# A change to a kernel

A Trainium2 kernel in Tile. Each change is traced through the code before it is run; then its result is given, and at the end why.

## The inputs

The reference program's inputs, by name, type and shape:

~~~text
L0_attn_hidden_states: float32 [8, 256, 128]
L0_attn_Wq: float32 [256, 128]
L0_attn_Wk: float32 [256, 128]
L0_attn_Wv: float32 [1024, 128]
L0_attn_Wo: float32 [128, 1024]
L0_attn_g_weight: float32 [64]
L0_ffn_gate_w: float32 [2, 128]
L0_ffn_w1: float32 [2, 128, 512]
L0_ffn_b1: float32 [2, 512]
L0_ffn_w2: float32 [2, 512, 128]
L0_ffn_b2: float32 [2, 128]
L0_ffn_sw1: float32 [128, 512]
L0_ffn_sb1: float32 [512]
L0_ffn_sw2: float32 [512, 128]
L0_ffn_sb2: float32 [128]
L1_attn_W_qkv: float32 [128, 384]
L1_attn_W_o: float32 [128, 128]
L1_ffn_Wg: float32 [8, 128]
L1_ffn_W1: float32 [8, 256, 128]
L1_ffn_W2: float32 [8, 256, 128]
L1_ffn_W3: float32 [8, 128, 256]
~~~

## The kernel

This version passes the check below. Parts that the changes do not touch are left out, as marked.

~~~python
import math
from contextlib import ExitStack
import numpy as np
import concourse.bass as bass
import concourse.tile as tile
from concourse import mybir
from concourse.masks import make_identity
from concourse._compat import with_exitstack
F32 = mybir.dt.float32
BF16 = mybir.dt.bfloat16
I32 = mybir.dt.int32
AF = mybir.ActivationFunctionType
ALU = mybir.AluOpType
AX = mybir.AxisListType
P = 128
B, T, D = 8, 256, 128
NT = B * T // P
TG = 4
NG = NT // TG
GW = TG * P
NH = 16
FD = 16
HD = 64
DH = 8
HID = 512
E, F = 8, 256
NFC = E * F // P
SN = 2 * TG + E - 1
SW = D + 2
SC = 3 * P
# ... lines 31 to 34 left out
S_GW, S_WG, S_B1, S_G = 0, 2, 10, 22
C_COS, C_SIN, C_M2, C_M4, C_TRI, C_TWO, C_SEL, C_ONE, C_LOW, C_FULL, C_TILE, C_DEST, C_END = 0, 256, 512, 514, 518, 582, 614, 742, 746, 748, 752, 767, 775
# ... lines 37 to 83 left out
):
# ... lines 85 to 87 left out
    cpool = ctx.enter_context(tc.tile_pool(name="const", bufs=1))
    xpool = ctx.enter_context(tc.tile_pool(name="x", bufs=6))
    gpool = ctx.enter_context(tc.tile_pool(name="group", bufs=2))
    hpool = ctx.enter_context(tc.tile_pool(name="hidden", bufs=4))
    spool = ctx.enter_context(tc.tile_pool(name="stat", bufs=4))
# ... lines 93 to 95 left out
    wpool = layer0.enter_context(tc.tile_pool(name="work", bufs=3))
    lpool = layer0.enter_context(tc.tile_pool(name="layer0", bufs=2))
# ... lines 98 to 102 left out
    def bank(name):
        f = turns.pop(0)
        turns.append(f)
        return f(name)
# ... lines 107 to 122 left out
    cst = load(consts, C_END, "cst", nc.gpsimd)
    wv_sb = load(wv, 1024, "wv", nc.scalar, lpool)
    sml = load(small, 23, "sml", nc.gpsimd)
    wo_raw = hpool.tile([P, 8 * D], F32, tag="hid", name="wo_raw")
    nc.scalar.dma_start(wo_raw, wo)
    xs = {0: load_x(0)}
    for g in range(1, NG):
        xts[g] = load_xt(g)
        xs[g] = load_x(g)
    w1_sb = load(w1, 3 * HID, "w1", nc.sync, w0pool)
    w2_sb = load(w2, 3 * HID, "w2", nc.sync, w0pool)
    b2_sb = load(b2, D, "b2", nc.gpsimd)
# ... lines 135 to 137 left out
    ident = cpool.tile([P, P], F32, tag="ident", name="ident")
# ... lines 139 to 142 left out
        t = wpool.tile([P, SC], F32, tag="at", name=name)
# ... lines 144 to 163 left out
    before = cpool.tile([P, P], BF16, tag="before", name="before")
# ... lines 165 to 176 left out
    slots = [
        dram.tile([SN * P, SW], F32, tag=f"slots{g}", name=f"slots{g}") for g in range(NG)
    ]
    answers = [
        dram.tile([2 * GW, D], F32, tag=f"answers{g}", name=f"answers{g}") for g in range(NG)
    ]
    empty = cpool.tile([P, SW], F32, tag="empty", name="empty")
    nc.gpsimd.memset(empty, 0.0)
    nc.gpsimd.memset(empty[:, D + 1 : D + 2], 1e6)
    for t in slots:
        nc.sync.dma_start(
            t.rearrange("(t p) w -> p t w", p=P),
            empty.unsqueeze(1).broadcast_to([P, SN, SW]),
# ... lines 190 to 197 left out
    wo_sb = lpool.tile([P, 8, D], F32, tag="wo", name="wo_sb", bufs=1)
    nc.vector.tensor_scalar_mul(
        wo_sb.rearrange("p c d -> p (c d)"), wo_raw, sml[:, S_G : S_G + 1]
    )
# ... lines 202 to 214 stand in the diff
            nc.tensor.transpose(pt[:, t * P : (t + 1) * P], src[:, t, :], ident)
        if dst is None:
            dst = gpool.tile([P, GW], F32, tag="xT", name=f"xT_{name}")
        if eng is nc.scalar:
            nc.scalar.copy(dst, pt)
        else:
# ... lines 221 to 238 stand in the diff
                mv[:, t, 0:1],
                rs[:, t : t + 1],
                ALU.subtract,
                ALU.mult,
            )
        return y
    SQ_SCALE = 0.25 * math.sqrt(0.5)
    def attention0():
        two = cst[:, C_TWO : C_TWO + 32]
        sel = cst[:, C_SEL : C_SEL + P]
        xsum = spool.tile([P, B], F32, tag="xsum", name="xsum", bufs=1)
        vsum = spool.tile([P, 8, B], F32, tag="vsum", name="vsum", bufs=1)
# ... lines 251 to 256 left out
        def project(g):
            xT = xts[g]
            qTs[g] = lpool.tile([P, 2, GW], F32, tag="qT", name=f"qT_{g}")
            kTs[g] = gpool.tile([P, 4, GW], F32, tag="kT", name=f"kT_{g}")
            vs[g] = [
                hpool.tile([P, 2, NH * HD], F32, tag="hid", name=f"v_{g}_{s}") for s in range(2)
            ]
            def queries(f):
                pq = bank(f"pq_{g}_{f}")
                nc.tensor.matmul(
                    pq, wqk_sb[:, f * P : (f + 1) * P], xT, start=True, stop=True
                )
                nc.scalar.copy(qTs[g][:, f, :], pq)
            def keys(f):
                pk = bank(f"pk_{g}_{f}")
                nc.tensor.matmul(
                    pk, wqk_sb[:, (2 + f) * P : (3 + f) * P], xT, start=True, stop=True
                )
                for j in range(2):
                    nc.vector.tensor_scalar_mul(
                        kTs[g][:, 2 * f + j, :], pk, cst[:, C_M2 + j : C_M2 + j + 1]
                    )
            def values(t, hf):
                pv = bank(f"pv_{g}_{t}_{hf}")
                w = slice(hf * 512, (hf + 1) * 512)
                nc.tensor.matmul(
                    pv, xT[:, t * P : (t + 1) * P], wv_sb[:, w], start=True, stop=True
                )
                nc.scalar.copy(vs[g][t // 2][:, t % 2, w], pv)
            out = []
            for hf in range(2):
                out += [(queries, hf), (keys, hf), (values, 0, hf), (values, 1, hf)]
            out += [(values, t, hf) for hf in range(2) for t in (2, 3)]
# ... lines 290 to 310 left out
        def scores(n):
            b, f, j = n // 4, n // 2 % 2, n % 2
            g, c = b // 2, (b % 2) * T
            qT, kT = qTs[g], kTs[g]
            ps = ps_q.tile([P, 4, 512], F32, tag="q", name=f"s_{n}")
# ... lines 316 to 332 left out
            at = wpool.tile([P, 4, SC], F32, tag="at", name=f"at_{n}")
# ... lines 334 to 343 left out
        def attend0(n):
            b, s = n // 4, n % 4
            at, v = ats.pop(n), vs[b // 2][b % 2]
# ... lines 347 to 380 left out
        def norms(b):
# ... lines 382 to 388 left out
            sd = spool.tile([P, 16, 2], F32, tag="sdr", name=f"sdr_{b}")
            nc.scalar.activation(
# ... lines 391 to 393 left out
                bias=eps_rms,
                scale=1.0 / HD,
# ... lines 396 to 398 left out
            rs = lpool.tile([P, 512], F32, tag="rs", name=f"rs_{b}", bufs=1)
            nc.vector.transpose(rs, rt)
            rs0[b] = rs
        def spread(b):
            rows = dram.tile([2, 4, 512], F32, tag="norms", name=f"nr_{b}", bufs=2)
            t = lpool.tile([P, 4, 512], F32, tag="bc", name=f"bc_{b}")
            for j in range(2):
                nc.sync.dma_start(rows[j], rs0[b][j:P:32, :])
            for j in range(2):
                nc.sync.dma_start(
                    t[j * HD : (j + 1) * HD], rows[j : j + 1].broadcast_to([HD, 4, 512])
                )
            for s in range(4):
                rs0[b, s] = t[:, s, :]
        def scaled(b, s):
            if b == B - 1:
                pb = bank(f"pbc_{b}{s}")
                r = slice(32 * s, 32 * s + 32)
                nc.tensor.matmul(pb, sel[r, :], rs0[b][r, :], start=True, stop=True)
            else:
                pb = rs0[b, s]
            yn = ys.pop(4 * b + s)
            nc.vector.tensor_mul(yn, yn, pb)
            ys[b, s] = yn.rearrange("p (c t) -> p c t", c=2)
        def outputs(b, q):
            g, t = b // 2, 2 * (b % 2) + q
            if q == 0:
                pys[b] = bank(f"po_{b}")
# ... lines 427 to 435 left out
            if t == 0:
                rs0["r", g] = gpool.tile([P, TG, D], F32, tag="r", name=f"r0_{g}")
            r = rs0["r", g]
            nc.vector.tensor_add(r[:, t, :], po, xs[g][:, t, :])
            if t == TG - 1:
                xs[g] = layernorm(r, f"a{g}")
        def drain():
            t = [hpool.tile([P, 4, GW], F32, tag="hid", name=f"f0_{i}") for i in range(2)]
            at = {"x0T": t[0][:, 0, :], "x1T": t[0][:, 1, :]}
            ring = [t[0][:, 2, :], t[0][:, 3, :], t[1][:, 0, :], t[1][:, 1, :]]
            used, ps = {"hq": 0, "ps": 0}, []
            def buf(name, _):
                if name in at:
                    return at[name]
                used["hq"] += 1
                return ring[used["hq"] % 4]
            def pbank(_):
                if not ps:
# ... lines 454 to 460 stand in the diff
            f(*a)
        sums()
# ... lines 463 to 474 stand in the diff
            if n == n_steps - 2:
                first0 = drain()
                work += first0[:1]
            if n == n_steps - 1:
                work += first0[1:2]
            if n == n_steps:
                work += first0[2:]
            for b in range(B):
                k = n - 5 - 4 * b
                if k == 0:
                    norms(b)
                    if b < B - 1:
                        spread(b)
                if b < B - 1:
# ... lines 489 to 492 left out
                            scaled(b, s)
                else:
                    if k in (1, 2):
                        scaled(b, 2 * k - 2)
# ... lines 497 to 503 stand in the diff
        def split():
            pd = bank(f"pd_{g}")
            nc.tensor.matmul(pd, gdiff, got["x"], start=True, stop=True)
            got[0] = buf("x0T", g)
            nc.vector.scalar_tensor_tensor(
                got[0], pd, 0.0, got["x"], ALU.is_ge, ALU.mult
            )
            got[1] = buf("x1T", g)
            nc.gpsimd.tensor_sub(got[1], got["x"], got[0])
        def up(n):
            k = (8 + n) % 12
            ph = pbank(f"ph_{g}_{n}")
            nc.tensor.matmul(
                ph,
                w1_sb[:, k * P : (k + 1) * P],
                got[("x", 0, 1)[n // 4]],
                start=True,
                stop=True,
# ... lines 522 to 528 stand in the diff
        def down(n):
            k = (8 + n) % 12
            if n == 0:
                got["o"] = obank(f"pf_{g}")
            nc.tensor.matmul(
                got["o"],
                w2_sb[:, k * P : (k + 1) * P],
                hq.pop(n),
# ... lines 537 to 539 left out
        def back():
            got["y"] = buf("hq", f"{g}_y")
            nc.scalar.activation(got["y"], got["o"], AF.Identity, bias=b2col)
        def ended():
            pt = pbank(f"pb_{g}")
# ... lines 545 to 566 stand in the diff
            [P, GW], F32, tag=name, name=f"{name}_{g}", bufs=3 if name == "hq" else 1
        )
    def o_bank(name):
        return ps_o.tile([P, 512], F32, tag="o", name=name)
# ... lines 571 to 573 left out
        return ps_q.tile([P, 2, 512], F32, tag="q", name=name)[:, 0, :]
    def mid_done():
        nonlocal mpool
        mid_pools.close()
# ... lines 578 to 587 stand in the diff
            lpool.tile([P, 2, P], F32, tag=f"mx{i}", name=f"mx{i}", bufs=1) for i in range(2)
        ]
        for t in maxima:
            nc.gpsimd.memset(t, 0.0)
        vaug = []
        for i in range(2):
            t = lpool.tile([P, TG, NH, 32], F32, tag=f"vaug{i}", name=f"vaug{i}", bufs=1)
            nc.gpsimd.memset(t, 1.0)
            vaug.append(t)
        rows = [slice(32 * i, 32 * i + 32) for i in range(4)]
        def pairs(name):
            return [
                ps_q.tile([P, 2, 512], F32, tag="q", name=f"{name}_{h}") for h in range(2)
            ]
        def inputs(g):
            rot = {}
            def turn():
                rot["x"] = transposed(xs[g], f"b{g}", nc.scalar)
                qT = lpool.tile([P, 2, GW], F32, tag="rq", name=f"rq_{g}")
# ... lines 607 to 613 stand in the diff
                    pq, w[:, n * P : (n + 1) * P], rot["x"], start=True, stop=True
                )
                t = lpool.tile([P, 2, T], F32, tag="part", name=f"part_{g}_{n}{part}")
                nc.vector.scalar_tensor_tensor(
# ... lines 618 to 620 left out
                    cst[:, tab : tab + T].unsqueeze(1).broadcast_to([P, 2, T]),
                    ALU.mult,
                    ALU.mult,
                )
                rot[n, part] = t
                if part == 1:
                    full = lpool.tile([P, GW], F32, tag="rk", name=f"rk_{g}_{n}", bufs=1)
# ... lines 628 to 645 stand in the diff
                    nc.tensor.matmul(
                        pv[:, t * P : (t + 1) * P],
                        rot["x"][:, t * P : (t + 1) * P],
                        wqkv_sb[:, 2 * P : 3 * P],
                        start=True,
                        stop=True,
                    )
                nc.scalar.copy(
# ... lines 654 to 665 stand in the diff
            ps = pairs(f"sa_{b}{part}")
            js = slice(0, 4) if part == 0 else slice(2 * part - 2, 2 * part)
            n_low = (3, 2, 1)[part]
            q = slice(c, c + P) if part == 0 else slice(c + P, c + T)
            k = slice(c, c + P) if part == 0 else slice(c, c + T)
            for i, r in enumerate(rows):
                o = ps[i // 2][:, i % 2, :]
                nc.tensor.matmul(
                    o.rearrange("p (j k) -> p j k", j=js.stop - js.start)[:, :n_low, :],
                    qT[r, 0, q],
                    kT[r, js.start : js.start + n_low, k],
# ... lines 677 to 679 left out
            for i, r in enumerate(rows):
                if part == 1:
                    break
                o = ps[i // 2][:, i % 2, :]
                nc.tensor.matmul(
                    o.rearrange("p (j k) -> p j k", j=js.stop - js.start)[:, n_low, :],
                    qT[r, 1, q],
                    kT[r, 3, k],
# ... lines 688 to 690 left out
            for i in range(4):
                o = ps[i // 2][:, i % 2, :]
# ... lines 693 to 703 left out
            for h in range(2):
                nc.vector.tensor_reduce(
                    mx[:, 2 * h : 2 * h + 2, 3 * js.start : 3 * js.stop - 2 : 3],
                    ps[h].rearrange("p i (j k) -> p i j k", j=js.stop - js.start),
# ... lines 708 to 711 left out
        def turn_maxima(b):
            pt = bank(f"pmx_{b}")
            for q in range(2):
                nc.tensor.transpose(pt[:, q * P : (q + 1) * P], maxima[b % 2][:, q, :], ident)
            qT, c = state[b // 2][0], (b % 2) * T
            qms[b] = lpool.tile([P, 2, T], F32, tag="qm", name=f"qm_{b}")
            for j, rows_free in enumerate((low, high)):
# ... lines 719 to 726 left out
        def weights(b, part):
            kT = state[b // 2][1]
            c = (b % 2) * T
            ps = pairs(f"sb_{b}{part}")
# ... lines 731 to 760 left out
        def attend1(b, j):
# ... lines 762 to 779 left out
            if jj == 1:
                nc.scalar.copy(ysb[b][:, 2 * jp : 2 * jp + 2, :], pa)
        def turned(b, q):
            pt = bank(f"pyt_{b}{q}")
            for j in range(4):
                nc.tensor.transpose(
                    pt[:, j * P : (j + 1) * P], ysb[b][:, j, q * P : (q + 1) * P], ident
                )
            heads = pt.rearrange("p (n r) -> p n r", r=32)
            den = spool.tile([P, NH, 1], F32, tag="den", name=f"den_{b}{q}")
            nc.vector.reciprocal(den, heads[:, :, DH : DH + 1])
            if q == 0:
                aug[b] = lpool.tile([P, 2, D], F32, tag="y1", name=f"y1_{b}")
            nc.vector.tensor_mul(
                aug[b][:, q, :].rearrange("p (n d) -> p n d", d=DH),
                heads[:, :, 0:DH],
                den.broadcast_to([P, NH, DH]),
            )
        def back1(b):
            y = aug.pop(b)
            pt = bank(f"pyu_{b}")
            for q in range(2):
                nc.tensor.transpose(pt[:, q * P : (q + 1) * P], y[:, q, :], ident)
            yTs[b] = lpool.tile([P, T], F32, tag="y1T", name=f"y1T_{b}")
            nc.scalar.copy(yTs[b], pt[:, :T])
        def ended1(b):
            g, s = b // 2, b % 2
            yT = yTs.pop(b)
            po = bank(f"pz_{b}")
# ... lines 809 to 816 left out
            if s == 0:
                rs[g] = gpool.tile([P, TG, D], F32, tag="r", name=f"r2_{g}")
            nc.vector.tensor_add(
                rs[g][:, 2 * s : 2 * s + 2, :],
                po[:, : 2 * P].rearrange("p (q d) -> p q d", q=2),
# ... lines 822 to 845 stand in the diff
                    out=slots[g],
                    out_offset=bass.IndirectOffsetOnAxis(
                        ap=slot_is[g][:, t, r : r + 1], axis=0
                    ),
                    in_=pay[r][:, t, :],
                    in_offset=None,
# ... lines 852 to 872 stand in the diff
            if s == LATE:
                turns.extend([a_bank, q_bank, q_bank])
            if 0 <= b < B:
                if k == 0:
                    turn_maxima(b)
            if k % 2 == 0 and 0 <= b + 1 < B:
                largest(b + 1, k // 2)
            if k % 2 == 1 and 0 <= b < B:
                weights(b, k // 2)
            for f, *a in fixed.pop(s, ()):
# ... lines 883 to 892 stand in the diff
                n = 6
            for _ in range(min(n, len(queue))):
                f, *a = queue.pop(0)
                if f is not None:
                    f(*a)
# ... lines 898 to 911 stand in the diff
                nc.tensor.matmul(
                    pg[:, E * t : E * (t + 1)],
                    got["xT"][:, t * P : (t + 1) * P],
                    sml[:, S_WG : S_WG + E],
# ... lines 916 to 926 stand in the diff
        other = s.unsqueeze(2).broadcast_to(shape)
        own = s.unsqueeze(3).broadcast_to(shape)
        gt = spool.tile(shape, F32, tag="gt", name=f"gt_{g}", bufs=1)
        nc.vector.tensor_tensor(gt, other, own, ALU.is_gt)
        ge = spool.tile(shape, F32, tag="ge", name=f"ge_{g}", bufs=1)
        nc.vector.tensor_tensor(ge, other, own, ALU.is_ge)
        ge_f = ge.rearrange("p t a b -> p t (a b)")
        nc.vector.tensor_mul(
            ge_f,
            ge_f,
            cst[:, C_TRI : C_TRI + E * E].unsqueeze(1).broadcast_to([P, TG, E * E]),
        )
# ... lines 939 to 944 stand in the diff
        ex = spool.tile([P, TG, E], F32, tag="ex", name=f"ex_{g}")
        nc.scalar.activation(ex, s, AF.Exp)
        num = spool.tile([P, TG, E], F32, tag="num", name=f"num_{g}")
        nc.vector.scalar_tensor_tensor(num, rank, 2.0, ex, ALU.is_lt, ALU.mult)
        den = spool.tile([P, TG, 1], F32, tag="gden", name=f"gden_{g}")
        nc.vector.tensor_reduce(den, num, AX.X, ALU.add)
        rec = spool.tile([P, TG, 1], F32, tag="grec", name=f"grec_{g}")
# ... lines 952 to 963 stand in the diff
            nc.vector.tensor_reduce(pay[n][:, :, D : D + 1], w[:, :, n, :], AX.X, ALU.add)
# ... lines 965 to 972 stand in the diff
        nc.tensor.matmul(
            pc[:, : E * (n + 1)],
            before,
            chosen.rearrange("p t e -> p (t e)"),
# ... lines 977 to 979 left out
        for t in range(n):
            nc.tensor.matmul(
                pcv[:, t + 1 :, :],
                ones_bf,
                chosen[:, t : t + 1, :].broadcast_to([P, n - t, E]),
# ... lines 985 to 990 stand in the diff
        nc.vector.tensor_tensor(
            q,
            cnt[:, n, :].unsqueeze(2).broadcast_to([P, E, n]),
            cst[:, C_FULL : C_FULL + n].unsqueeze(1).broadcast_to([P, E, n]),
            ALU.is_gt,
        )
        tiles = spool.tile([P, E], F32, tag="tiles", name=f"tiles_{g}", bufs=1)
        nc.vector.tensor_reduce(tiles, q, AX.X, ALU.add)
        w = spool.tile([P, E, E], F32, tag="cw", name=f"cw_{g}", bufs=1)
        nc.vector.tensor_tensor(
            w,
            tiles.unsqueeze(1).broadcast_to([P, E, E]),
            cst[:, C_TRI : C_TRI + E * E].rearrange("p (a b) -> p a b", a=E),
            ALU.mult,
        )
        base = spool.tile([P, E], F32, tag="base", name=f"base_{g}", bufs=1)
        nc.vector.tensor_reduce(base, w, AX.X, ALU.add)
        place = spool.tile([P, n, E], F32, tag="place", name=f"place_{g}", bufs=1)
        nc.vector.scalar_tensor_tensor(
            place,
            base.unsqueeze(1).broadcast_to([P, n, E]),
            float(P),
            cnt[:, 0:n, :],
            ALU.mult,
            ALU.add,
        )
        pick2 = spool.tile([P, n, 2, E], F32, tag="pick2", name=f"pick2_{g}", bufs=1)
        nc.vector.tensor_tensor(
            pick2, ranked, place.unsqueeze(2).broadcast_to([P, n, 2, E]), ALU.mult
        )
        slot = spool.tile([P, n, 2], F32, tag="slot", name=f"slot_{g}", bufs=1)
        nc.vector.tensor_reduce(slot, pick2, AX.X, ALU.add)
        slot_i = spool.tile([P, n, 2], I32, tag="slot_i", name=f"slot_i_{g}", bufs=2)
        nc.vector.tensor_copy(slot_i, slot)
        nc.vector.tensor_add(base, base, tiles)
        u = spool.tile([P, SN, E], F32, tag="cu", name=f"cu_{g}", bufs=1)
        nc.vector.tensor_tensor(
            u,
            base.unsqueeze(1).broadcast_to([P, SN, E]),
            cst[:, C_TILE : C_TILE + SN].unsqueeze(2).broadcast_to([P, SN, E]),
            ALU.is_le,
        )
        nets = spool.tile([P, SN], F32, tag="nets", name=f"nets_{g}", bufs=1)
        nc.vector.tensor_reduce(nets, u, AX.X, ALU.add)
        nets_i = spool.tile([P, SN], I32, tag="nets_i", name=f"nets_i_{g}", bufs=3)
        nc.vector.tensor_scalar_min(nets_i, nets, float(E - 1))
        return slot_i, nets_i
# ... lines 1038 to 1044 stand in the diff
        def fetch(c):
            k = min(TG, SN - c * TG)
            xg[c] = mpool.tile([P, TG, SW], F32, tag="xg", name=f"xg_{g}{c}", bufs=3)
            nc.sync.dma_start(
                xg[c][:, :k, :],
                slots[g][c * GW : c * GW + k * P, :].rearrange("(t p) w -> p t w", p=P),
            )
        def turn_in(c):
            k = min(TG, SN - c * TG)
            pt = bank(f"px_{g}{c}")
# ... lines 1055 to 1061 stand in the diff
            nc.gpsimd.tensor_copy(di[c][:, :k], xg[c][:, :k, D + 1])
            if c + 2 < n_chunks:
                fetch(c + 2)
        def up(i):
            net[i] = nc.values_load(
                nets_i[0:1, i : i + 1],
# ... lines 1068 to 1070 left out
                skip_runtime_bounds_check_because="a count of at most 8, and no more than 7",
            )
            ph = bank(f"pg_{g}{i}")
            nc.tensor.matmul(
                ph,
                xT[i // TG][:, (i % TG) * P : (i % TG + 1) * P],
                e12_sb[:, bass.ds(net[i], 1), :].rearrange("p e f -> p (e f)"),
# ... lines 1078 to 1098 stand in the diff
            )
        def down(m):
            k = min(2, SN - 2 * m)
            po = bank(f"pd1_{g}{m}")
            yg = mpool.tile([P, 2, D], F32, tag="yg", name=f"yg_{g}{m}", bufs=3)
            for a in range(k):
                i = 2 * m + a
                for c in range(2):
                    nc.tensor.matmul(
                        po[:, a * P : (a + 1) * P],
                        hT[m][:, 2 * a + c, :],
                        e3_sb[:, bass.ds(net[i], 1), c * D : (c + 1) * D].rearrange(
                            "p e d -> p (e d)"
                        ),
                        start=(c == 0),
                        stop=(c == 1),
                    )
            for a in range(k):
# ... lines 1117 to 1123 stand in the diff
                        yg[:, a, :], po[:, a * P : (a + 1) * P], AF.Copy, scale=gt
                    )
                j = nc.gpsimd.indirect_dma_start(
                    out=answers[g],
                    out_offset=bass.IndirectOffsetOnAxis(ap=di[c][:, t : t + 1], axis=0),
                    in_=yg[:, a, :],
                    in_offset=None,
                    bounds_check=2 * GW - 1,
# ... lines 1132 to 1168 stand in the diff
        tc.manual_schedule(engines={mybir.EngineType.PE}),
    ):
        attention0()
    early.close()
    mid_pools = ExitStack()
    route = ctx.enter_context(tc.tile_pool(name="route", bufs=3, reuse_waits="tile"))
    e12_sb = load(e12, 2 * E * F, "e12", nc.sync, route).rearrange("p (e f) -> p e f", e=E)
    e3_sb = load(e3, E * F, "e3", nc.sync, route).rearrange("p (e d) -> p e d", e=E)
    lpool = ctx.enter_context(tc.tile_pool(name="layer1", bufs=2, reuse_waits="tile"))
    midpool = mid_pools.enter_context(tc.tile_pool(name="mid", bufs=1, side="right", reuse_waits="tile"))
    ps_q = ctx.enter_context(tc.tile_pool(name="ps_q", bufs=2, space=bass.MemoryType.PSUM, reuse_waits="tile"))
    ps_a = ctx.enter_context(tc.tile_pool(name="ps_a", bufs=1, space=bass.MemoryType.PSUM, reuse_waits="tile"))
# ... lines 1181 to 1187 stand in the diff
    "x",
    "xt",
    "wqk",
    "wv",
# ... lines 1192 to 1203 left out
def laid_out(i):
# ... lines 1205 to 1213 left out
    return {
        "x": i["L0_attn_hidden_states"].reshape(B * T, D),
        "wqk": np.concatenate([i["L0_attn_Wq"].T, i["L0_attn_Wk"].T], 1),
        "xt": i["L0_attn_hidden_states"].reshape(B * T, D).T,
        "wv": i["L0_attn_Wv"].reshape(NH, HD, D)[HEADS].reshape(NH * HD, D).T,
        "wo": chunks(i["L0_attn_Wo"].T.reshape(NH, HD, D)[HEADS].reshape(NH * HD, D), 8),
# ... lines 1220 to 1230 left out
        "w2": chunks(w2.reshape(12 * P, D), 12),
        "wqkv": np.concatenate([qkv[:, order], qkv[:, 2 * D :]], 1),
        "wsw": qkv[:, order].reshape(D, 2 * NH, 2, DH // 2)[:, :, ::-1].reshape(D, 2 * D),
        "wo1": i["L1_attn_W_o"].reshape(4, 4, DH, D).transpose(1, 0, 2, 3).reshape(D, D),
        "e12": np.concatenate([i["L1_ffn_W1"], i["L1_ffn_W2"]], 1).reshape(2 * E * F, D).T,
        "e3": chunks(i["L1_ffn_W3"].transpose(0, 2, 1).reshape(E * F, D), NFC),
        "consts": shape_constants(),
    }
def kernel(**inputs):
# ... lines 1240 to 1244 left out
    for name in _ORDER:
        a = np.ascontiguousarray(given[name])
        arrays[f"in_{name}"] = a
        args.append(
            nc.dram_tensor(
# ... lines 1250 to 1252 left out
    args.append(nc.dram_tensor("out_0", (B * T, D), F32, kind="ExternalOutput").ap())
# ... lines 1254 to 1257 left out
~~~

## The check

Each version is built for the chip and then run in the instruction-level simulator with its race detector on. The run must end, and the outputs must be finite and agree with the reference within bounds. A version can fail by a data race, a semaphore race, a deadlock, NaN or inf, wrong values, a read of memory that it has not written, or a refusal by the build. The simulator fills memory that was never written with NaN and refuses most reads of bytes that still belong to an earlier tile. Tile gives a tile its slot at its first write; tiles of one tag take their slots in the order in which the code first writes them, while other ready work may be reordered; a deadlock over slots is found when the kernel is built.

## Change 1, to the kernel above

~~~diff
--- before.py
+++ after.py
@@ -202,13 +202,14 @@
     ones3 = cpool.tile([3, 1], F32, tag="ones3", name="ones3")
     nc.gpsimd.memset(ones3, 1.0)
     b2col = cpool.tile([P, 1], F32, tag="b2col", name="b2col")
-    pb = bank("pb")
-    nc.tensor.matmul(pb[:, 0:1], b2_sb, ones3, start=True, stop=True)
-    nc.vector.tensor_copy(b2col, pb[:, 0:1])
     gcol = cpool.tile([P, 1], F32, tag="gcol", name="gcol")
-    nc.vector.tensor_sub(gcol, sml[:, S_GW : S_GW + 1], sml[:, S_GW + 1 : S_GW + 2])
     gdiff = cpool.tile([P, P], F32, tag="gdiff", name="gdiff")
-    nc.vector.tensor_copy(gdiff, gcol.broadcast_to([P, P]))
+    def network_constants():
+        pb = bank("pb")
+        nc.tensor.matmul(pb[:, 0:1], b2_sb, ones3, start=True, stop=True)
+        nc.vector.tensor_copy(b2col, pb[:, 0:1])
+        nc.vector.tensor_sub(gcol, sml[:, S_GW : S_GW + 1], sml[:, S_GW + 1 : S_GW + 2])
+        nc.vector.tensor_copy(gdiff, gcol.broadcast_to([P, P]))
     def transposed(src, name, eng, pbank=None, dst=None):
         pt = (pbank or bank)(f"pt_{name}")
         for t in range(TG):
@@ -221,18 +222,25 @@
             nc.vector.tensor_copy(dst, pt)
         return dst
     def layernorm(r, name, y=None):
-        mv = spool.tile([P, TG, 2], F32, tag="mv", name=f"mv_{name}")
-        for t in range(TG):
+        return scaled_rows(r, name, spreads(r, name), y)
+    def spreads(r, name):
+        n = r.shape[1]
+        mv = spool.tile([P, n, 2], F32, tag="mv", name=f"mv_{name}")
+        for t in range(n):
             st = spool.tile([P, 6], F32, tag="bn", name=f"bn_{name}_{t}")
             nc.vector.bn_stats(st, r[:, t, :])
             nc.vector.bn_aggr(mv[:, t, :], st)
-        sd = spool.tile([P, TG], F32, tag="sd", name=f"sd_{name}")
+        sd = spool.tile([P, n], F32, tag="sd", name=f"sd_{name}")
         nc.scalar.activation(sd, mv[:, :, 1], AF.Sqrt, bias=eps_ln)
-        rs = spool.tile([P, TG], F32, tag="rs", name=f"rs_{name}")
+        rs = spool.tile([P, n], F32, tag="rs", name=f"rs_{name}")
         nc.vector.reciprocal(rs, sd)
+        return mv, rs
+    def scaled_rows(r, name, spread, y=None):
+        mv, rs = spread
+        n = r.shape[1]
         if y is None:
-            y = xpool.tile([P, TG, D], F32, tag="x", name=f"x_{name}")
-        for t in range(TG):
+            y = xpool.tile([P, n, D], F32, tag="x", name=f"x_{name}")
+        for t in range(n):
             nc.vector.tensor_scalar(
                 y[:, t, :],
                 r[:, t, :],
@@ -454,7 +462,7 @@
                     ps.append(ps_q.tile([P, 4, 512], F32, tag="q", name="pf0"))
                 used["ps"] += 1
                 return ps[0][:, used["ps"] % 3, :]
-            return ffn0(0, buf, pbank, lambda _: ps[0][:, 3, :])
+            return ffn0(0, buf, pbank, lambda _: ps[0][:, 3, :], lambda n: n % 2)
         n_steps = 4 * B
         work = project(0)
         for f, *a in work[:4]:
@@ -463,12 +471,14 @@
         work = work[4:]
         for n in range(n_steps + 8):
             if n < n_steps:
-                if n % 8 == 2 and n // 8 + 1 < NG:
+                if n % 8 == 4 and n // 8 + 1 < NG:
                     work += project(n // 8 + 1)
                 scores(n)
             if 1 <= n <= n_steps:
                 attend0(n - 1)
-            for _ in range(2 if n < n_steps else 7):
+            if n == 12:
+                network_constants()
+            for _ in range((2, 2, 1, 1)[n % 4] if n < n_steps else 7):
                 if work:
                     f, *a = work.pop(0)
                     f(*a)
@@ -497,7 +507,7 @@
                         scaled(b, 2 * k - 1)
                     if k in (2, 3):
                         outputs(b, k - 2)
-    def ffn0(g, buf, pbank, obank):
+    def ffn0(g, buf, pbank, obank, even):
         got, hq = {}, {}
         def turn():
             got["x"] = transposed(xs[g], f"f{g}", nc.scalar)
@@ -522,7 +532,7 @@
             )
             h = hq[n] = buf("hq", f"{g}_{n}")
             bias = sml[:, S_B1 + k : S_B1 + k + 1]
-            if n % 3 < 2:
+            if even(n):
                 nc.scalar.activation(h, ph, AF.Relu, bias=bias)
             else:
                 nc.vector.tensor_scalar(h, ph, bias, 0.0, ALU.add, ALU.max)
@@ -545,22 +555,24 @@
             for t in range(TG):
                 w = slice(t * P, (t + 1) * P)
                 nc.tensor.transpose(pt[:, w], got["y"][:, w], ident)
-            r = gpool.tile([P, TG, D], F32, tag="r", name=f"r1_{g}")
+            r = got["r"] = gpool.tile([P, TG, D], F32, tag="r", name=f"r1_{g}")
             nc.vector.tensor_add(r, pt.rearrange("p (t d) -> p t d", t=TG), xs[g])
-            xs[g] = layernorm(r, f"f{g}")
-        out = [(turn,), (split,), (up, 0)]
-        for n in range(1, 12):
-            out += [(up, n), (down, n - 1)]
-        return out + [(down, 11), (back,), (ended,)]
+            got["s"] = spreads(r, f"f{g}")
+        def normed():
+            xs[g] = scaled_rows(got["r"], f"f{g}", got["s"])
+        out = [(turn,), (split,), (up, 0), (up, 1)]
+        for n in range(2, 12):
+            out += [(up, n), (down, n - 2)]
+        return out + [(down, 10), (down, 11), (back,), (ended,), (normed,)]
     def in_line(lists):
-        out = lists[0][:2]
+        out = lists[0][:4]
         for i, pieces in enumerate(lists):
-            body, after = pieces[2:-1], lists[i + 1] if i + 1 < len(lists) else None
-            if i:
-                body = body[1:]
-            if after:
-                body = body[:-3] + after[0:1] + body[-3:] + after[1:3]
-            out += body + pieces[-1:]
+            body, ends = pieces[4:-2], pieces[-2:]
+            if i + 1 < len(lists):
+                after = lists[i + 1]
+                body = body[:-4] + after[0:1] + body[-4:] + after[1:3]
+                ends = ends[:1] + after[3:4] + ends[1:]
+            out += body + ends
         return out
     def mid(name, g):
         return midpool.tile(
@@ -578,10 +590,13 @@
         first.close()
         mpool = ctx.enter_context(tc.tile_pool(name="layer2", bufs=2, side="right", reuse_waits="tile"))
         turns.append(o_bank)
+    slot, later = [0], None
     def second_half():
         fixed, queue = {}, []
-        def at(slot, *piece):
-            fixed.setdefault(slot, []).append(piece)
+        def at(s, *piece):
+            fixed.setdefault(s, []).append(piece)
+        nonlocal later
+        later = at
         qms, prs, aug, ysb, yTs, pas, state, rs = {}, {}, {}, {}, {}, {}, {}, {}
         low, high = cst[:, C_LOW : C_LOW + 1], cst[:, C_LOW + 1 : C_LOW + 2]
         maxima = [
@@ -607,7 +622,6 @@
                 kT = gpool.tile([P, 4, GW], F32, tag="kT", name=f"kr_{g}")
                 state[g] = qT, kT, vaug[g % 2]
             def rotated(n, part):
-                qT, kT, _ = state[g]
                 w, tab = ((wqkv_sb, C_COS), (wsw_sb, C_SIN))[part]
                 pq = bank(f"pr_{g}_{n}_{part}")
                 nc.tensor.matmul(
@@ -628,18 +642,21 @@
                     nc.gpsimd.tensor_add(
                         full.rearrange("p (s t) -> p s t", s=2), rot[n, 0], rot[n, 1]
                     )
-                    if n == 0:
-                        for j, rows_kept in enumerate((high, low)):
-                            nc.scalar.activation(qT[:, j, :], full, AF.Copy, scale=rows_kept)
-                    else:
-                        for j in range(4):
-                            nc.scalar.activation(
-                                kT[:, j, :],
-                                full,
-                                AF.Identity,
-                                scale=cst[:, C_M4 + j : C_M4 + j + 1],
-                                bias=cst[:, C_ONE + j : C_ONE + j + 1],
-                            )
+                    rot[n] = full
+            def masked(n):
+                qT, kT, _ = state[g]
+                if n == 0:
+                    for j, rows_kept in enumerate((high, low)):
+                        nc.scalar.activation(qT[:, j, :], rot[0], AF.Copy, scale=rows_kept)
+                else:
+                    for j in range(4):
+                        nc.scalar.activation(
+                            kT[:, j, :],
+                            rot[1],
+                            AF.Identity,
+                            scale=cst[:, C_M4 + j : C_M4 + j + 1],
+                            bias=cst[:, C_ONE + j : C_ONE + j + 1],
+                        )
             def values():
                 pv = bank(f"pw_{g}")
                 for t in range(TG):
@@ -654,12 +671,13 @@
                     vaug[g % 2][:, :, :, 0:DH].rearrange("p t h d -> p (t h) d"),
                     pv.rearrange("p (n d) -> p n d", d=DH),
                 )
-            s = 12 * g - 10
+            s = 12 * g - 12
             at(s, turn)
             for n in range(2):
-                at(s + 1 + n, rotated, 1 - n, 0)
-                at(s + 1 + n, rotated, 1 - n, 1)
-            at(s + 3, values)
+                at(s + 1 + 2 * n, rotated, 1 - n, 0)
+                at(s + 1 + 2 * n, rotated, 1 - n, 1)
+                at(s + 2 + 2 * n, masked, 1 - n)
+            at(s + 2, values)
         def largest(b, part):
             qT, kT, _ = state[b // 2]
             c = (b % 2) * T
@@ -822,24 +840,25 @@
                 xs[g][:, 2 * s : 2 * s + 2, :],
             )
             if s == 1:
-                pay = [
-                    route.tile([P, TG, SW], F32, tag=f"pay{r}", name=f"pay{g}{r}")
-                    for r in range(2)
-                ]
-                xs[g] = layernorm(rs[g], f"b{g}", pay[0][:, :, 0:D])
-                nc.scalar.copy(pay[1][:, :, 0:D], xs[g])
-                routed(g, pay, 6 * (b + 2) + 2)
-        nets, slot_is, lists = {}, {}, {}
+                at(6 * (b + 2) + 4, normed1, g, spreads(rs[g], f"b{g}"))
+        def normed1(g, spread):
+            pay = [
+                route.tile([P, TG, SW], F32, tag=f"pay{r}", name=f"pay{g}{r}") for r in range(2)
+            ]
+            xs[g] = scaled_rows(rs[g], f"b{g}", spread, pay[0][:, :, 0:D])
+            nc.scalar.copy(pay[1][:, :, 0:D], xs[g])
+            routed(g, pay, 12 * g + 22)
+        nets, slot_is = {}, {}
         def routed(g, pay, s):
-            turn, scores, count = gates(g, xs[g], pay)
-            def counted():
-                slot_is[g], nets[g] = count()
-            at(s + 2, turn)
-            at(s + 3, scores)
-            at(s + 5, counted)
+            turn, scores, chances, count, places = gates(g, xs[g], pay)
+            def placed():
+                slot_is[g], nets[g] = places()
+            late = g == NG - 1
+            for i, piece in zip((1, 2, 3, 4, 5) if late else (2, 3, 4, 5, 7), (turn, scores, count, placed, chances)):
+                at(s + i, piece)
             for t in range(TG):
-                at(s + 7 + t, sent, g, pay, t)
-            at(s + 11, begun, g)
+                at(s + (6 + t // 2 if late else 8 + t), sent, g, pay, t)
+            at(s + (9 if late else 12), begun, g)
         def sent(g, pay, t):
             for r in range(2):
                 i = nc.gpsimd.indirect_dma_start(
@@ -852,21 +871,23 @@
                 )
                 apart(i, f"slots{g}")
         def begun(g):
-            pieces = networks(g, nets[g], lists.pop(g - 1, []))
+            pieces = networks(g, nets[g])
             i = max(len(queue) - 8, 0)
             queue[i:i] = pieces[:2]
             queue.extend(pieces[2:] if i else [(None,)] * 4 + pieces[2:])
-            lists[g] = joined(g)
         for g in range(NG):
             inputs(g)
         for b in range(B):
             at(6 * (b + 1) + 5, turned, b, 0)
             at(6 * (b + 1) + 5, turned, b, 1)
-            at(6 * (b + 2) + 1, back1, b)
-            at(6 * (b + 2) + 2, ended1, b)
-        queue += in_line([ffn0(g, mid, bank, o_bank) for g in range(1, NG)])
-        s = -12
+            at(6 * (b + 2) + 2, back1, b)
+            at(6 * (b + 2) + 3, ended1, b)
+        queue += in_line(
+            [ffn0(g, mid, bank, o_bank, lambda _: slot[0] % 2 == 0) for g in range(1, NG)]
+        )
+        s = -14
         while s < 6 * B or fixed or queue:
+            slot[0] = s
             b, k = s // 6, s % 6
             if s == FREE:
                 mid_done()
@@ -883,10 +904,10 @@
                 f(*a)
             n, left = 0, len(queue)
             if s < FREE and left:
-                ends = [i for i, f in enumerate(queue) if f[0].__name__ == "ended"]
-                n = -(-(ends[0] + 1) // (12 * (NG - len(ends)) - 11 - s))
+                ends = [i for i, f in enumerate(queue) if f[0].__name__ == "normed"]
+                n = -(-(ends[0] + 1) // (12 * (NG - len(ends)) - 13 - s))
             elif s < LATE:
-                n = 2
+                n = 2 - s % 2
             elif s < LAST:
                 n = -(-left // (LAST - s))
             else:
@@ -898,14 +919,11 @@
             if 1 <= k <= 4 and 0 <= b - 1 < B:
                 attend1(b - 1, k - 1)
             s += 1
-        for pieces in lists.pop(NG - 1):
-            for f, *a in pieces:
-                f(*a)
     def gates(g, x3, pay):
         got = {}
         def turn():
             dst = route.tile([P, GW], F32, tag="gT", name=f"gT_{g}", bufs=1)
-            got["xT"] = transposed(x3, f"g{g}", nc.vector, dst=dst)
+            got["xT"] = transposed(x3, f"g{g}", nc.scalar, dst=dst)
         def scores():
             pg = bank(f"pe_{g}")
             for t in range(TG):
@@ -916,11 +934,17 @@
                     start=True,
                     stop=True,
                 )
-            got["chosen"], got["ranked"] = chances(g, pg, pay)
+            got["ranks"] = ranks(g, pg)
         def count():
-            return places(g, got["chosen"], got["ranked"])
-        return turn, scores, count
-    def chances(g, pg, pay):
+            got["counts"] = counts(g, got["ranks"][2])
+        return (
+            turn,
+            scores,
+            lambda: chances(g, *got["ranks"], pay),
+            count,
+            lambda: places(g, got["counts"], got["ranks"][3]),
+        )
+    def ranks(g, pg):
         s = spool.tile([P, TG, E], F32, tag="gs", name=f"gs_{g}")
         nc.vector.tensor_copy(s.rearrange("p t e -> p (t e)"), pg[:, : E * TG])
         shape = [P, TG, E, E]
@@ -939,6 +963,14 @@
         nc.vector.tensor_max(gt, gt, ge)
         rank = spool.tile([P, TG, E], F32, tag="rank", name=f"rank_{g}")
         nc.vector.tensor_reduce(rank, gt, AX.X, ALU.add)
+        chosen = route.tile([P, TG + 1, E], BF16, tag="chosen", name=f"chosen_{g}")
+        nc.gpsimd.memset(chosen[:, TG, :], 0.0)
+        nc.vector.tensor_single_scalar(chosen[:, 0:TG, :], rank, 2.0, op=ALU.is_lt)
+        ranked = route.tile([P, TG, 2, E], F32, tag="ranked", name=f"ranked_{g}")
+        for n in range(2):
+            nc.vector.tensor_single_scalar(ranked[:, :, n, :], rank, float(n), op=ALU.is_equal)
+        return s, rank, chosen, ranked
+    def chances(g, s, rank, chosen, ranked, pay):
         top = spool.tile([P, TG, 1], F32, tag="top", name=f"top_{g}")
         nc.vector.tensor_reduce(top, s, AX.X, ALU.max)
         nc.vector.tensor_sub(s, s, top.broadcast_to([P, TG, E]))
@@ -952,12 +984,6 @@
         nc.vector.reciprocal(rec, den)
         gt = spool.tile([P, TG, E], F32, tag="gate", name=f"gate_{g}")
         nc.vector.tensor_mul(gt, num, rec.broadcast_to([P, TG, E]))
-        chosen = route.tile([P, TG + 1, E], BF16, tag="chosen", name=f"chosen_{g}")
-        nc.gpsimd.memset(chosen[:, TG, :], 0.0)
-        nc.vector.tensor_single_scalar(chosen[:, 0:TG, :], rank, 2.0, op=ALU.is_lt)
-        ranked = route.tile([P, TG, 2, E], F32, tag="ranked", name=f"ranked_{g}")
-        for n in range(2):
-            nc.vector.tensor_single_scalar(ranked[:, :, n, :], rank, float(n), op=ALU.is_equal)
         w = spool.tile([P, TG, 2, E], F32, tag="gw", name=f"gw_{g}")
         nc.vector.tensor_mul(w, ranked, gt.unsqueeze(2).broadcast_to([P, TG, 2, E]))
         for n in range(2):
@@ -965,8 +991,7 @@
             nc.vector.tensor_copy(
                 pay[n][:, :, D + 1], cst[:, C_DEST + n : C_DEST + 2 * TG : 2]
             )
-        return chosen, ranked
-    def places(g, chosen, ranked):
+    def counts(g, chosen):
         n = TG
         pc = bank(f"pc1_{g}")
         pcv = pc[:, : E * (n + 1)].rearrange("p (t e) -> p t e", e=E)
@@ -985,6 +1010,9 @@
                 start=False,
                 stop=(t == n - 1),
             )
+        return pcv
+    def places(g, pcv, ranked):
+        n = TG
         cnt = spool.tile([P, n + 1, E], F32, tag="cnt", name=f"cnt_{g}", bufs=1)
         nc.vector.tensor_copy(cnt, pcv)
         q = spool.tile([P, E, n], F32, tag="cq", name=f"cq_{g}", bufs=1)
@@ -1038,7 +1066,7 @@
     def apart(i, group):
         tc.declare_no_dep(i.ins, group=group, reason="each row is written once")
         tc.add_to_no_dep_group(group, i.ins)
-    def networks(g, nets_i, beside):
+    def networks(g, nets_i):
         xg, xT, h, hT, di, gs, net = {}, {}, {}, {}, {}, {}, {}
         n_chunks = -(-SN // TG)
         n_pairs = -(-SN // 2)
@@ -1055,7 +1083,10 @@
             for t in range(k):
                 nc.tensor.transpose(pt[:, t * P : (t + 1) * P], xg[c][:, t, 0:D], ident)
             xT[c] = mpool.tile([P, GW], F32, tag="xTs", name=f"xTs_{g}{c}")
-            nc.vector.tensor_copy(xT[c][:, : k * P], pt[:, : k * P])
+            if slot[0] % 2 == 0 and slot[0] < LATE:
+                nc.scalar.copy(xT[c][:, : k * P], pt[:, : k * P])
+            else:
+                nc.vector.tensor_copy(xT[c][:, : k * P], pt[:, : k * P])
             gs[c] = spool.tile([P, TG], F32, tag="gs4", name=f"gs4_{g}{c}")
             nc.gpsimd.tensor_copy(gs[c][:, :k], xg[c][:, :k, D])
             di[c] = spool.tile([P, TG], I32, tag="di", name=f"di_{g}{c}")
@@ -1078,21 +1109,24 @@
                 start=True,
                 stop=True,
             )
-            if i % 2 == 0:
-                h[i // 2] = mpool.tile([P, 2, F], F32, tag="hg", name=f"hg_{g}{i}")
+            h[i] = mpool.tile([P, F], F32, tag="hg", name=f"hg_{g}{i}", bufs=4)
             sl = mpool.tile([P, F], F32, tag="sl", name=f"sg_{g}{i}")
-            nc.scalar.activation(sl, ph[:, 0:F], AF.Tanh, scale=0.5)
-            nc.vector.scalar_tensor_tensor(sl, sl, 1.0, ph[:, 0:F], ALU.add, ALU.mult)
-            nc.vector.scalar_tensor_tensor(
-                h[i // 2][:, i % 2, :], sl, 0.5, ph[:, F : 2 * F], ALU.mult, ALU.mult
-            )
+            if slot[0] < LATE:
+                nc.scalar.activation(sl, ph[:, 0:F], AF.Tanh, scale=0.5)
+                nc.vector.scalar_tensor_tensor(sl, sl, 1.0, ph[:, 0:F], ALU.add, ALU.mult)
+                nc.vector.scalar_tensor_tensor(
+                    h[i], sl, 0.5, ph[:, F : 2 * F], ALU.mult, ALU.mult
+                )
+            else:
+                nc.scalar.activation(sl, ph[:, 0:F], AF.Silu)
+                nc.vector.tensor_mul(h[i], ph[:, F : 2 * F], sl)
         def turn(m):
             k = min(2, SN - 2 * m)
             pt = bank(f"pt_{g}{m}")
             for a in range(k):
                 for c in range(2):
                     w = slice((2 * a + c) * P, (2 * a + c + 1) * P)
-                    nc.tensor.transpose(pt[:, w], h[m][:, a, c * P : (c + 1) * P], ident)
+                    nc.tensor.transpose(pt[:, w], h[2 * m + a][:, c * P : (c + 1) * P], ident)
             hT[m] = mpool.tile([P, 4, P], F32, tag="hT", name=f"hT_{g}{m}")
             nc.scalar.copy(
                 hT[m][:, : 2 * k].rearrange("p a q -> p (a q)"), pt[:, : 2 * k * P]
@@ -1117,7 +1151,7 @@
                 i = 2 * m + a
                 c, t = i // TG, i % TG
                 gt = gs[c][:, t : t + 1]
-                if a == 0:
+                if a == 0 and slot[0] >= LATE:
                     nc.vector.tensor_scalar_mul(yg[:, a, :], po[:, a * P : (a + 1) * P], gt)
                 else:
                     nc.scalar.activation(
@@ -1132,37 +1166,55 @@
                     oob_is_err=False,
                 )
                 apart(j, f"answers{g}")
+            if m == n_pairs - 1:
+                joined(g)
         out = [(fetch, 0), (fetch, 1), (turn_in, 0)]
         for m in range(n_pairs + 2):
             for i in (2 * m, 2 * m + 1):
                 if i < SN:
                     out.append((up, i))
-            if m % 2 == 0 and m // 2 + 1 < n_chunks:
-                out.append((turn_in, m // 2 + 1))
+                if i == 2 * m and m % 2 == 0 and m // 2 + 1 < n_chunks:
+                    out.append((turn_in, m // 2 + 1))
             if 0 <= m - 1 < n_pairs:
                 out.append((turn, m - 1))
             if m - 2 >= 0:
                 out.append((down, m - 2))
-            if m > 0 and beside:
-                out += beside.pop(0)
         return out
     def joined(g):
         got = {}
         def fetched():
-            got["y"] = mpool.tile([P, TG, 2, D], F32, tag="yb", name=f"yb_{g}", bufs=1)
-            nc.sync.dma_start(
-                got["y"], answers[g].rearrange("(t p r) d -> p t r d", t=TG, r=2)
-            )
-        def added():
-            r, y = got["y"][:, :, 0, :], got["y"][:, :, 1, :]
+            y = got["y"] = mpool.tile([P, TG, 2, D], F32, tag="yb", name=f"yb_{g}", bufs=1)
+            a = answers[g].rearrange("(t p r) d -> p t r d", t=TG, r=2)
+            if g < NG - 1:
+                nc.sync.dma_start(y, a)
+            else:
+                for t in range(TG):
+                    (nc.sync, nc.scalar)[t % 2].dma_start(y[:, t], a[:, t])
+        def added(ts):
+            r, y = got["y"][:, ts, 0, :], got["y"][:, ts, 1, :]
             nc.vector.tensor_add(r, r, y)
-            nc.vector.tensor_add(r, r, xs[g])
-        def stored():
-            y = layernorm(got["y"][:, :, 0, :], f"o{g}", got["y"][:, :, 1, :])
-            nc.sync.dma_start(
-                out[g * GW : (g + 1) * GW, :].rearrange("(t p) d -> p t d", p=P), y
-            )
-        return [[(fetched,)], [], [], [(added,)], [(stored,)]]
+            nc.vector.tensor_add(r, r, xs[g][:, ts, :])
+        def spread(ts):
+            got["s", ts.start] = spreads(got["y"][:, ts, 0, :], f"o{g}{ts.start}")
+        def stored(ts):
+            y = scaled_rows(
+                got["y"][:, ts, 0, :], f"o{g}", got["s", ts.start], got["y"][:, ts, 1, :]
+            )
+            (nc.sync, nc.scalar)[ts.start // 2 % 2].dma_start(
+                out[g * GW + ts.start * P : g * GW + ts.stop * P, :].rearrange(
+                    "(t p) d -> p t d", p=P
+                ),
+                y,
+            )
+        s = slot[0] + 3 - slot[0] % 2
+        later(s, fetched)
+        if g < NG - 1:
+            for i, f in enumerate((added, spread, stored)):
+                later(s + 2 + 2 * i, f, slice(0, TG))
+        else:
+            for h in range(2):
+                for f in (added, spread, stored):
+                    later(s + 1, f, slice(2 * h, 2 * h + 2))
     with (
         layer0,
         tc.tile_pool(name="ps_q", bufs=1, space=bass.MemoryType.PSUM) as ps_q,
@@ -1181,7 +1233,7 @@
     ps_m = ctx.enter_context(tc.tile_pool(name="ps_m", bufs=2, space=bass.MemoryType.PSUM, reuse_waits="tile"))
     ps_o = ctx.enter_context(tc.tile_pool(name="ps_o", bufs=1, space=bass.MemoryType.PSUM, reuse_waits="tile"))
     mpool = None
-    FREE, LATE, LAST = 26, 6 * (B + 1), 6 * (B + 1) + 14
+    FREE, LATE, LAST = 24, 6 * (B + 1), 6 * (B + 1) + 14
     with tc.manual_schedule(engines={mybir.EngineType.PE}):
         second_half()
 _ORDER = [
~~~

### Trace

1. Inventory, in diff order.
- The `pb`, `b2col`, `gdiff` work moves into `network_constants()`, called at n == 12.
- `layernorm` splits into `spreads` and `scaled_rows`, with tags mv, sd, rs sized by n.
- `ffn0` gains `even`. In layer 0, `project` moves to n % 8 == 4, with 2,2,1,1 pops.
- `down` lags `up` by two, `normed` is split off, and `in_line` is re-cut.
- `slot` and `later` are new. `inputs` moves from 12g-10 to 12g-12 with `masked` split out, and `values` moves from s+3 to s+2.
- `normed1` and `routed` get new slots. `back1` and `ended1` come one slot later. Queue rates change.
- `gates` splits into ranks, counts, places and chances. The `chosen` and `ranked` writes move.
- `turn_in` and the scaling in `down` choose an engine by slot. `hg` becomes [P, F] with bufs=4. Silu is used from LATE on.
- `joined` goes through `later`. FREE becomes 24.

2. Are `b2col` and `gdiff` written before use? `split` first runs from `first0[1:2]` at n = 31, and the constants are traced at n = 12. Closed by `if n == 12:`. The moved `bank("pb")` may shift the bank rotation beside `pys[b]`. The lines holding the layer 0 `turns` and the calls to `outputs` for b < 7 are left out, so this stays a small open risk.

3. Does the slower pop rate starve layer 0? `project` gives 12 pieces, four of them done up front.
- n=0 pops q1,k1; n=1 v01,v11; n=2 v20; n=3 v30; n=4 v21,v31; n=5 q0,k0 of group 1; n=6 v00; n=7 v10.
- `scores(8)` needs q0,k0 (n=5). `attend0(8)` at n=9 needs v00,v10 (n=6,7). `attend0(6)` at n=7 needs v21,v31 (n=4).
- Each period adds 12 and pops 12, and the list is empty after n=28. `turn` then runs at 30, `split` at 31 and the `up` pieces from 32, after `scores(31)` has taken its `q` tile. All of these are in time.

4. Does the two-step lag overrun `hq` (bufs=3)? At `up(n)` the live tiles are n-2, n-1 and n, and `down(n-2)` follows before `up(n+1)`. At a join, y and the next h0 are live, and `ended` precedes the next `up 1`. The drain's ring has four places. `ps_o` is taken at `down(0)`, which comes after the earlier `back`. The three slots suffice.

5. Can the new divisor be zero? With three `normed` left it is -1 - s, which is 1 at s = -2, and everything through the first `normed` is popped there. The others end at s = 10 and s = 22. `mid_done` is at 24 and `begun(0)` at 34, so no `None` piece meets `.__name__`. Inputs for g=1,2 start at 0 and 12, after their `normed`.

6. Rows of `inputs(g)`: with s = 12g-12, `turn` is at 12g-12, `rotated` 1 at 12g-11, `masked` 1 and `values` at 12g-10, `rotated` 0 at 12g-9, `masked` 0 at 12g-8.
- Is `rk` (bufs=1) free? `masked(1)` reads it at 12g-10, before the 12g-9 write.
- Is `kT` of g-2 free? Its last reader is `weights(2g-3, 2)` at slot 6(2g-3)+5 = 12g-13, before 12g-10.
- Is the result early enough? `largest(2g, 0)` runs at 12g-6, after 12g-8.

7. Is `vaug[g % 2]` free when `values` rewrites it? It is not rotated by the pool: two tiles are made once, and `state[g] = qT, kT, vaug[g % 2]` hands the same tile to groups g-2 and g.
- The readers are attention pieces: `if 1 <= k <= 4 and 0 <= b - 1 < B:` calls `attend1(b - 1, k - 1)` with b = s // 6. Batch 2g-3, the last of group g-2, therefore runs at slots 12g-11 to 12g-8.
- For g = 2, batch 1 has `attend1(1, 0)` at s=13, `(1, 1)` at 14, `(1, 2)` at 15 and `(1, 3)` at 16.
- `values` for g = 2 now runs at s = 12 + 2 = 14. Within a slot, `for f, *a in fixed.pop(s, ()):` comes before `attend1`. The copy `vaug[g % 2][:, :, :, 0:DH]` is thus traced before `attend1(1, 1..3)`.
- Before the change s was 14 and `values` was at 17, one slot after the last reader at 16.
- For g = 3, `values` is at 26, and batch 3 attends at 25 to 28, so three of its four pieces are hit too.

8. Could a dependency save it? Tile orders accesses by trace order. The write is traced first, so the later matmuls wait for it and read group g's values with batch 2g-3's weights. There is no race and no unwritten read; the numbers are finite. The body of `attend1` is left out, but no printed line offers another source of layer 1 values, and `pv` is copied only to `vaug`. `turned` at 6(b+1)+5 = 17 confirms that the four pieces belong to slots 13 to 16.

9. Remaining places.
- `hg`: at `up(2m+1)` h 2m-2 to 2m+1 are live, four of four. `hT` holds two.
- Routing for group 0: transpose 24, scores 25, count 26, places 27, chances 29, sent 30 to 33, begun 34. `chances` writes columns D and D+1 of `pay` before `sent`.
- `pay0` (bufs=3): group 3 first writes at 58. `networks(0)` ends about s=57, so `added(0)` is traced at 61. Its inputs need only the fetch and earlier PE work, so it can run ahead of the waiting write; no cycle appears.
- `pc1` stays live from count to places, and its reader is a DVE copy that needs no later PE work.
- The `r` tag holds at most one r1 and one r2 tile.
- Silu times the up half equals the former tanh form. `tensor_mul` has one PSUM input, as the Trainium skill's PSUM page requires of VectorE.
- `joined` schedules to a future slot, and the loop continues while `fixed` is nonempty.

10. Weighing. The overwritten `vaug` is certain on every schedule, since trace order fixes it. It corrupts three of four attention pieces for batches 1 and 3 in layer 1, then the routing and output. The bank shift at n = 12 is only a possibility. The forecast is that the run ends and its finite outputs disagree with the reference.

Verdict before the run: it gives wrong values (chance of passing: 7 in 100).

### Result

The version deadlocked.

~~~text
DeadlockException: Deadlock detected!
Tile yb_3_5522 (needed by I-5524, InstDMACopy from kernel.py::1192) is waiting for a slot of tag 'yb' of pool 'layer2' (bufs=1); all of that tag's slots are held by yb_2_5520.
If the tiles on a line above must be live at the same time, raise bufs= for their tag or give some of them another tag.
  line 1306, in kernel: with tile.TileContext(nc) as tc:
~~~

## Trying a fix

`yb_3_5522`, wanted by group 3's fetch I-5524, waits for the one `yb` slot, held by `yb_2_5520`. At slot 67 `begun(3)` makes 47 queue entries with `LAST - s` equal to 1, so all are popped and both `joined(2)` and `joined(3)` choose 69. Group 3's `spread` is traced at 70, group 2's at 73. First writes follow code order within `bn` and `mv`: group 2's statistics wait for group 3's, which wait for `yb_3`. The new `later(s, fetched)` timing sets this off. Each fetch must be traced after the previous group's `stored`; remembering that slot costs no SBUF, unlike `bufs=2`. Reuse before the last reader also occurs in step 7's `vaug`; moving `values` to `s + 5` restores 17 and 29.

~~~diff
--- before.py
+++ after.py
@@ -591,5 +591,5 @@
         mpool = ctx.enter_context(tc.tile_pool(name="layer2", bufs=2, side="right", reuse_waits="tile"))
         turns.append(o_bank)
-    slot, later = [0], None
+    slot, later = [0, 0], None
     def second_half():
         fixed, queue = {}, []
@@ -678,5 +678,5 @@
                 at(s + 1 + 2 * n, rotated, 1 - n, 1)
                 at(s + 2 + 2 * n, masked, 1 - n)
-            at(s + 2, values)
+            at(s + 5, values)
         def largest(b, part):
             qT, kT, _ = state[b // 2]
@@ -1207,5 +1207,6 @@
                 y,
             )
-        s = slot[0] + 3 - slot[0] % 2
+        s = max(slot[0] + 3 - slot[0] % 2, slot[1])
+        slot[1] = s + 6
         later(s, fetched)
         if g < NG - 1:
~~~

Fetches move to slots 59, 65, 71 and 77, with the earlier `stored` traced first even in a shared slot, so no statistic precedes its predecessor. `values` for groups 2 and 3 follows the last `attend1` at 16 and 28 and precedes first use at 31 and 43. No memory is added. The remaining risk is left-out code: bank turns around the moved `values` and the constants at n = 12, or wrong values that the deadlock hid. Chance of passing: 77 in 100.

The patched version passed the check.

The passing run bears out the order over `yb`; the `values` hunk was not tested alone, and the patched version was not run on a chip. The patch cures the fault, giving up the late joins' overlapping trace order. "Each fetch must be traced after the previous group's `stored`" is too strong: group 2's fetch at 69 preceded `stored(1)` at 71 and got its slot. "Fetches move" holds only for groups 2 and 3.

## Why change 1 failed

By the check's text, tiles of one tag are first written in code order; a slot is free again only after its tile's last use. While every slot of a tag is held, the last use that would free a slot must not need a first write that another tag puts behind the waiting tile's readers. Before the change it did not: `networks(g, nets[g], lists.pop(g - 1, []))` traced one group's join beside the next group's networks, and the last join came after the loop.

On a chip. The build stops while the instructions are being ordered, so no program exists and nothing reaches a chip.

The trace in hindsight. Step 9 went wrong. "`joined` schedules to a future slot, and the loop continues while `fixed` is nonempty" closed `joined` without computing the slots for groups 2 and 3. It had counted group 0 (`added` at 61) and stopped there. Step 10's forecast that the run ends was false for the same reason.

Steps 2 and 3 also count the drain one step early. The pops stand before `if n == n_steps - 2:` in the loop, so `turn` runs at n = 31, `split` at 32 and the `up` pieces from 33. Their conclusions about the order are not changed by this.

The printed rate formula, `begun` at 67, `s = slot[0] + 3 - slot[0] % 2`, `later(s + 2 + 2 * i, f, slice(0, TG))` and `bufs=1` were enough to find the collision. An overlap alone does not decide it: group 1 stores at 71, after group 2's fetch at 69. That one can be reordered, because group 1's `spread` is traced before that fetch and its `stored` needs no new tile.

The `vaug` overwrite of steps 7 and 8 follows from the printed slots if the left-out body of `attend1` reads `vaug`, as step 8 infers; no run shows it, since the build stopped first. The patched version mends it together with the deadlock.

To carry over. When a change moves a tile's first write or its readers onto computed schedule slots, run the queue arithmetic through every group. For each tag, check whether a tile's first write is traced before the last reader of the tile whose slot it needs, and whether the first-write order of other tags then closes a cycle.
